# Reordering the per-step instruction plan of the attention part: query projection, query normalise and transpose, and the placement of weight transposes

A Trainium2 kernel in raw Bass, reviewed for correctness before it was run.

## The reference

~~~python
import numpy as np
import jax
import jax.numpy as jnp
def _softmax(x, axis=-1):
    return jax.nn.softmax(x, axis=axis)
def _gelu(x):
    return jax.nn.gelu(x, approximate=True)
def _silu(x):
    return jax.nn.silu(x)
def _sigmoid(x):
    return jax.nn.sigmoid(x)
def _layernorm(x, axis=-1, eps=1e-05):
    m = jnp.mean(x, axis=axis, keepdims=True)
    v = jnp.var(x, axis=axis, keepdims=True)
    return (x - m) / jnp.sqrt(v + eps)
def _scatter_add(tgt, idx, src, axis=0):
    return tgt.at[idx].add(src)
def _segment_sum(src, seg, n):
    return jax.ops.segment_sum(src, seg, n)
kernel_name = 'mk_seq_preln_d1_jaxref_r8_961147'
def setup_inputs(seed: int=0):
    np.random.seed(seed)
    _w = jnp.asarray
    def _L0_attn_setup():
        import jax, jax.numpy as jnp
        import numpy as np
        import math
        B, S, DM = (1, 256, 512)
        H, HKV, HD = (32, 8, 128)
        EPS = 1e-06
        NEG_INF = -1e+30
        def _alibi_slopes(n_heads: int) -> np.ndarray:
            start = 2 ** (-2 ** (-(math.log2(n_heads) - 3)))
            return np.array([start * start ** i for i in range(n_heads)], dtype=np.float32)
        def _rmsnorm(t, w):
            tf = t.astype(jnp.float32)
            inv = jax.lax.rsqrt(jnp.mean(tf * tf, axis=-1, keepdims=True) + EPS)
            return (tf * inv * w).astype(t.dtype)
        key = jax.random.key(seed)
        ks = jax.random.split(key, 5)
        std = 0.02
        return {'x': jax.random.normal(ks[0], (B, S, DM), dtype=jnp.float32), 'Wq': jax.random.normal(ks[1], (H * HD, DM), dtype=jnp.float32) * std, 'Wk': jax.random.normal(ks[2], (HKV * HD, DM), dtype=jnp.float32) * std, 'Wv': jax.random.normal(ks[3], (HKV * HD, DM), dtype=jnp.float32) * std, 'Wo': jax.random.normal(ks[4], (H * HD, DM), dtype=jnp.float32).T * (std / math.sqrt(2 * 32)), 'q_norm_w': jnp.ones((HD,), dtype=jnp.float32), 'k_norm_w': jnp.ones((HD,), dtype=jnp.float32)}
    _L0_attn_in = _L0_attn_setup()
    def _L0_ffn_setup():
        import jax, jax.numpy as jnp
        import numpy as np
        ALPHA = 32
        R = 16
        SCALING = ALPHA / R
        key = jax.random.key(seed)
        k1, k2, k3, k4 = jax.random.split(key, 4)
        B_, S, D = (4, 256, 512)
        H, r, O = (8, R, 512)
        x = jax.random.normal(k1, (B_, S, D), dtype=jnp.float32)
        A = jax.random.normal(k2, (H, r, D), dtype=jnp.float32) * 0.02
        Bm = jax.random.normal(k3, (H, O, r), dtype=jnp.float32) * 0.02
        Wr = jax.random.normal(k4, (H, D), dtype=jnp.float32) * 0.02
        br = jnp.zeros((H,), dtype=jnp.float32)
        return {'x': x, 'A': A, 'B': Bm, 'Wr': Wr, 'br': br}
    _L0_ffn_in = _L0_ffn_setup()
    _d = {'L0_attn_x': _L0_attn_in['x'], 'L0_attn_Wq': _L0_attn_in['Wq'], 'L0_attn_Wk': _L0_attn_in['Wk'], 'L0_attn_Wv': _L0_attn_in['Wv'], 'L0_attn_Wo': _L0_attn_in['Wo'], 'L0_attn_q_norm_w': _L0_attn_in['q_norm_w'], 'L0_attn_k_norm_w': _L0_attn_in['k_norm_w'], 'L0_ffn_A': _L0_ffn_in['A'], 'L0_ffn_B': _L0_ffn_in['B'], 'L0_ffn_Wr': _L0_ffn_in['Wr'], 'L0_ffn_br': _L0_ffn_in['br']}
    _x0 = _d['L0_attn_x']
    _d['L0_attn_x'] = jax.random.normal(jax.random.fold_in(jax.random.key(seed), 1), (2, 1024, 512), dtype=_x0.dtype)
    del _x0
    return _d
def reference(L0_attn_x, L0_attn_Wq, L0_attn_Wk, L0_attn_Wv, L0_attn_Wo, L0_attn_q_norm_w, L0_attn_k_norm_w, L0_ffn_A, L0_ffn_B, L0_ffn_Wr, L0_ffn_br):
    def _L0_attn_ref(x, Wq, Wk, Wv, Wo, q_norm_w, k_norm_w):
        import jax, jax.numpy as jnp
        import numpy as np
        import math
        B, S, DM = (1, 256, 512)
        H, HKV, HD = (32, 8, 128)
        EPS = 1e-06
        NEG_INF = -1e+30
        def _alibi_slopes(n_heads: int) -> np.ndarray:
            start = 2 ** (-2 ** (-(math.log2(n_heads) - 3)))
            return np.array([start * start ** i for i in range(n_heads)], dtype=np.float32)
        def _rmsnorm(t, w):
            tf = t.astype(jnp.float32)
            inv = jax.lax.rsqrt(jnp.mean(tf * tf, axis=-1, keepdims=True) + EPS)
            return (tf * inv * w).astype(t.dtype)
        b, s, _ = x.shape
        G = H // HKV
        q = (x @ Wq.T).reshape(b, s, H, HD).transpose(0, 2, 1, 3)
        k = (x @ Wk.T).reshape(b, s, HKV, HD).transpose(0, 2, 1, 3)
        v = (x @ Wv.T).reshape(b, s, HKV, HD).transpose(0, 2, 1, 3)
        q = _rmsnorm(q, q_norm_w)
        k = _rmsnorm(k, k_norm_w)
        qg = q.reshape(b, HKV, G, s, HD)
        scores = jnp.einsum('bkgqd,bksd->bkgqs', qg, k) / math.sqrt(HD)
        slopes = jnp.asarray(_alibi_slopes(H)).reshape(HKV, G)
        pos = jnp.arange(s, dtype=jnp.float32)
        rel = pos[None, :] - pos[:, None]
        bias = jnp.where(rel > 0, NEG_INF, slopes[:, :, None, None] * rel)
        attn = jax.nn.softmax(scores + bias[None], axis=-1)
        out = jnp.einsum('bkgqs,bksd->bkgqd', attn, v)
        out = out.reshape(b, H, s, HD).transpose(0, 2, 1, 3).reshape(b, s, H * HD)
        return out @ Wo.T
    def _L0_ffn_ref(x, A, B, Wr, br):
        import jax, jax.numpy as jnp
        import numpy as np
        ALPHA = 32
        R = 16
        SCALING = ALPHA / R
        H = A.shape[0]
        router_logits = jnp.einsum('bsd,hd->bsh', x, Wr) + br
        scores = H * jax.nn.softmax(router_logits, axis=-1)
        low = jnp.einsum('bsd,hrd->bshr', x, A)
        out = jnp.einsum('bshr,hor,bsh->bso', low, B, scores)
        return SCALING * out
    x = L0_attn_x
    x = x + _L0_attn_ref(_layernorm(x, axis=-1), L0_attn_Wq, L0_attn_Wk, L0_attn_Wv, L0_attn_Wo, L0_attn_q_norm_w, L0_attn_k_norm_w)
    x = x + _L0_ffn_ref(_layernorm(x, axis=-1), L0_ffn_A, L0_ffn_B, L0_ffn_Wr, L0_ffn_br)
    return x
_drawn_inputs = setup_inputs
def setup_inputs(seed=0):
    import zlib
    import numpy as np
    out = dict(_drawn_inputs(seed))
    spreads = {'L0_attn_q_norm_w': (1.0, 0.6), 'L0_attn_k_norm_w': (1.0, 0.6), 'L0_ffn_br': (0.0, 0.1)}
    factors = {'L0_attn_Wq': 3.269, 'L0_attn_Wk': 3.268}
    for name, (base, spread) in spreads.items():
        noise = np.random.default_rng([zlib.crc32(name.encode()), seed]).standard_normal(out[name].shape)
        drawn = base * np.exp(spread * noise) if base else spread * noise
        out[name] = jnp.asarray(drawn.astype(out[name].dtype))
    for name, factor in factors.items():
        out[name] = (out[name] * factor).astype(out[name].dtype)
    return out
~~~

## The kernel before

This version passed the check below.

Parts that the change does not touch are left out, as marked.

~~~python
import itertools
import math
from contextlib import ExitStack
import numpy as np
import concourse.bass as bass
from concourse import mybir
ALU = mybir.AluOpType
ACT = mybir.ActivationFunctionType
F32 = mybir.dt.float32
F32R = mybir.dt.float32r
P = 128
LN_EPS = 1e-5
RMS_EPS = 1e-6
NEG_INF = -1e30
LORA_SCALING = 32 / 16
BIG = 3e38
def alibi_slopes(n_heads):
    start = 2 ** (-2 ** (-(math.log2(n_heads) - 3)))
    return np.array([start * start ** i for i in range(n_heads)], dtype=np.float32)
def attention_lora_block(nc, x, Wq, Wk, Wv, Wo, q_norm_w, k_norm_w, A, B, Wr, br, out):
    NB, S, DM = x.shape
    HD = q_norm_w.shape[0]
    H = Wq.shape[0] // HD
    NG = Wk.shape[0] // HD
    G = H // NG
    NE, RK, _ = A.shape
    NT = S // P
    C = DM // P
    W512 = G * HD
    assert HD == P and W512 == 512 and DM == 512 and NE * RK == P and S == 1024
    slopes = alibi_slopes(H)
    CARRIERS = 16
    RING = 3
    LAG = RING - 1
    def q_parts(s):
        return [("q_part", s, c) for c in range(C)] + [("square_q", s)]
    def step(s, following):
        more_q = range(1, NT + 2 if following else NT)
        n = s
        turn = [("turn", "p", s - 1, j) for j in range(n)]
        value = [("values", s - 1, j) for j in range(n)]
        middle = [[turn[j + LAG], value[j]] for j in range(n - LAG)]
        last = value[max(0, n - LAG):]
        m = len(middle)
        cuts = [0, (m + 2) // 3, (2 * m + 2) // 3, m]
        part = [sum(middle[cuts[i]:cuts[i + 1]], []) for i in range(3)]
        weights = [[], [], [], []]
        if s == 0:
            weights = [[("turn", "wo", 0), ("turn", "wo", 1)], [("turn", "wo", 2)], [("turn", "wo", 3)], []]
        if following and NT - 4 <= s < NT - 2:
            weights[1] = [("turn", "wkv", s - (NT - 4))]
        if following and s == NT - 2:
            weights = [[("turn", "wq", 0)], [("turn", "wq", 1)], [("turn", "wq", 2), ("turn", "wq", 3)], []]
        plan = [("scores", s, 0)]
        plan += [("y", s - 2)] if s >= 2 else []
        plan += weights[0] + [("exp", s, 0)] + turn[:1]
        plan += [("scores", s, 1)] + turn[1:LAG] + part[0][:2] + [("exp", s, 1)] + weights[1] + part[0][2:]
        plan += [("scores", s, 2), ("invert", s, 0)] + part[1][:2] + weights[2] + [("exp", s, 2)]
        plan += [("normalise", s, 0), ("normalise", s, 1)] + part[1][2:]
        plan += [("norm_q", s + 1)] if s + 1 in more_q else []
        plan += [("scores", s, 3)] + part[2][:2] + weights[3] + [("exp", s, 3)] + part[2][2:]
        plan += [("turn", "q", s + 1)] if s + 1 in more_q else []
        q = q_parts(s + 2) if s + 2 in more_q and s + 2 < NT + 2 - (s == NT - 1) else []
        plan += q[:1] + last[:-1] + q[1:2] + [("invert", s, 1), ("normalise", s, 2), ("normalise", s, 3)] + last[-1:]
        return plan + q[2:] + ([("inv_q", s + 2)] if q else [])
    def tail(following):
        n, s = NT, NT - 1
        turn = [("turn", "p", s, j) for j in range(n)]
        value = [("values", s, j) for j in range(n)]
        pair = [[turn[j + LAG], value[j]] for j in range(n - LAG)]
        if not following:
            return [("y", NT - 2)] + turn[:LAG] + sum(pair, []) + value[n - LAG:] + [("y", NT - 1)]
        plan = [("kv", 0), ("y", NT - 2)] + turn[:LAG] + [("kv", 1)] + pair[0] + pair[1] + [("kv", 2)]
        plan += pair[2] + [("kv", 3), ("inv_k",)] + pair[3] + [("table", 0)] + pair[4] + pair[5]
        plan += value[n - 2:] + [("norm_k",)] + q_parts(NT + 1)[:2] + [("split_v",)] + q_parts(NT + 1)[2:]
        return plan + [("inv_q", NT + 1), ("turn", "k", 0), ("turn", "k", 1), ("table", 1), ("y", NT - 1), ("table", 2), ("table", 3)]
    PREPARE = ([("turn", "wkv", i) for i in range(C // 2)] + [("turn", "wq", c) for c in range(C)]
               + [("table", 0)] + [("kv", i) for i in range(NT // 2)] + [("inv_k",)] + q_parts(NT) + [("inv_q", NT)]
               + [("norm_k",), ("turn", "k", 0), ("turn", "k", 1), ("split_v",), ("norm_q", NT), ("turn", "q", NT)]
               + q_parts(NT + 1) + [("inv_q", NT + 1)] + [("table", h) for h in range(1, G)])
    GROUP = sum((step(s, True) for s in range(NT)), []) + tail(True)
    LAST_GROUP = sum((step(s, False) for s in range(NT)), []) + tail(False)
    UNIT_X, UNIT_LOW, n = {}, {}, 0
    for i in range(NT + 3):
        if i < NT:
            UNIT_X[i], n = n, n + 1
        if 0 <= i - 3 < NT:
            UNIT_LOW[i - 3], n = n, n + 1
    def signals(kind):
        return tuple(sum(x[0] == kind for x in plan) for plan in (PREPARE, GROUP, LAST_GROUP))
    q_counts = tuple(sum(x[0] == "q_part" and x[2] == C - 1 for x in plan) for plan in (PREPARE, GROUP, LAST_GROUP))
    COUNTS = {
        "turned": (3, NT, *signals("turn"), 2 * NT),
        "hi_done": (0, NT, *signals("turn"), 0),
        "lo_done": (3, NT, *signals("turn"), 2 * NT),
        "ln_stats": (0, NT, 0, 0, 0, NT), "ln_moments": (0, NT, 0, 0, 0, NT), "ln_var_eps": (0, 2, 0, 0, 0, 2),
        "ln_rstd": (0, 2, 0, 0, 0, 2), "xn_ready": (0, NT, 0, 0, 0, NT),
        "bias_ready": (0, 0, *signals("table"), 0),
        "kv_full": (0, 0, *signals("kv"), 0), "kv_squares": (0, 0, *signals("kv"), 0),
        "kv_copied": (0, 0, *signals("kv"), 0),
        "k_sum_eps": (0, 0, *signals("inv_k"), 0), "k_inv": (0, 0, *signals("inv_k"), 0),
        "k_normed": (0, 0, *signals("norm_k"), 0),
        "v_hi_done": (0, 0, *signals("split_v"), 0), "v_lo_done": (0, 0, *signals("split_v"), 0),
        "q_full": (0, 0, *q_counts, 0), "q_squares": (0, 0, *q_counts, 0), "q_sum_eps": (0, 0, *q_counts, 0),
        "q_inv": (0, 0, *q_counts, 0), "q_normed": (0, 0, *signals("norm_q"), 0),
        "s_full": (0, 0, *signals("scores"), 0), "s_max": (0, 0, *signals("scores"), 0),
        "p_exp": (0, 0, *signals("exp"), 0), "p_inv": (0, 0, *signals("invert"), 0),
        "p_ready": (0, 0, *signals("normalise"), 0),
        "o_full": (0, 0, *signals("y"), 0), "o_hi": (0, 0, *signals("y"), 0), "o_lo": (0, 0, *signals("y"), 0),
        "y_full": (0, 0, *signals("y"), 0), "y_added": (0, 0, *signals("y"), 0),
        "f_full": (0, 0, 0, 0, 0, NT), "f_max": (0, 0, 0, 0, 0, NT), "f_exp": (0, 0, 0, 0, 0, NT),
        "f_inv": (0, 0, 0, 0, 0, NT), "f_gate": (0, 0, 0, 0, 0, NT), "f_low": (0, 0, 0, 0, 0, NT),
        "f_out": (0, 0, 0, 0, 0, NT), "f_added": (0, 0, 0, 0, 0, NT),
    }
    def batch_at(name, b):
        pro, ln, prep, grp, last, ffn = COUNTS[name]
        return b * (ln + prep + (NG - 1) * grp + last + ffn) + pro
    def ln_at(name, b):
        return batch_at(name, b)
    def prepare_at(name, b):
        return batch_at(name, b) + COUNTS[name][1]
    def group_at(name, b, g):
        pro, ln, prep, grp, last, ffn = COUNTS[name]
        return batch_at(name, b) + g * grp + (ln + prep)
    def ffn_at(name, b):
        pro, ln, prep, grp, last, ffn = COUNTS[name]
        return batch_at(name, b) + (ln + prep + (NG - 1) * grp + last)
    def units(plan):
        return {x[1:]: n for n, x in enumerate(x for x in plan if x[0] == "turn")}
    def piece(s, j):
        return s * (s + 1) // 2 + j
    def follow(work, plan):
        for kind, *what in plan:
            if kind in work:
                work[kind](*what)
    with ExitStack() as ctx:
        def sb(name, shape, dt=F32):
            return ctx.enter_context(nc.sbuf_tensor(name, shape, dt))
        def psum(name, shape):
            return ctx.enter_context(nc.psum_tensor(name, shape, F32))
        def sem(name):
            return ctx.enter_context(nc.semaphore(name))
        xnT_hi = sb("xnT_hi", [P, C, S], F32R)
        xnT_lo = sb("xnT_lo", [P, C, S], F32R)
        y = sb("y", [P, NT, DM])
        wqT_hi = sb("wqT_hi", [P, C, W512], F32R)
        wqT_lo = sb("wqT_lo", [P, C, W512], F32R)
        wkvT_hi = sb("wkvT_hi", [P, C, 2 * HD], F32R)
        wkvT_lo = sb("wkvT_lo", [P, C, 2 * HD], F32R)
        woT_hi = sb("woT_hi", [P, G, DM], F32R)
        woT_lo = sb("woT_lo", [P, G, DM], F32R)
        wq_raw = sb("wq_raw", [P, G, DM])
        wkv_raw = sb("wkv_raw", [P, 2, DM])
        wo_raw = sb("wo_raw", [P, C, W512])
        kT_hi = sb("kT_hi", [P, S], F32R)
        kT_lo = sb("kT_lo", [P, S], F32R)
        v_hi = sb("v_hi", [P, NT, HD], F32R)
        v_lo = sb("v_lo", [P, NT, HD], F32R)
        rel = sb("rel", [P, S])
        bias = sb("bias", [P, G, S])
        probs = sb("probs", [P, 2, G, S])
        qn = sb("qn", [P, G, HD])
        qT_hi = sb("qT_hi", [P, 2, G, P], F32R)
        qT_lo = sb("qT_lo", [P, 2, G, P], F32R)
        pT_hi = sb("pT_hi", [P, RING, G * P], F32R)
        pT_lo = sb("pT_lo", [P, RING, G * P], F32R)
        oT_hi = sb("oT_hi", [P, G, P], F32R)
        oT_lo = sb("oT_lo", [P, G, P], F32R)
        arT = sb("arT", [P, C, P + NE])
        bT = sb("bT", [P, DM])
        ident = sb("ident", [P, P])
        slope_row = sb("slope_row", [P, H])
        minus_half = sb("minus_half", [P, NT])
        ln_eps = sb("ln_eps", [P, NT // 2])
        rms_eps = sb("rms_eps", [P, NT])
        scratch = sb("scratch", [P, CARRIERS, 1])
        wq_norm = sb("wq_norm", [P, 1])
        wk_norm = sb("wk_norm", [P, 1])
        wk_scaled = sb("wk_scaled", [P, 1])
        br_row = sb("br_row", [P, NE])
        stats = sb("stats", [P, NT, 6])
        moments = sb("moments", [P, NT, 2])
        var_eps = sb("var_eps", [P, NT])
        rstd = sb("rstd", [P, NT])
        k_sum = sb("k_sum", [P, NT])
        k_sum_eps_t = sb("k_sum_eps_t", [P, NT])
        k_inv_t = sb("k_inv_t", [P, NT])
        q_sum = sb("q_sum", [P, G])
        q_sum_eps_t = sb("q_sum_eps_t", [P, G])
        q_inv_t = sb("q_inv_t", [P, G])
        neg_max = sb("neg_max", [P, 2, G])
        p_sum = sb("p_sum", [P, 2, G])
        p_inv_t = sb("p_inv_t", [P, 2, G])
        f_neg_max = sb("f_neg_max", [P, NT])
        f_sum = sb("f_sum", [P, NT])
        f_inv_t = sb("f_inv_t", [P, NT])
        slots = probs[:].rearrange("p a h s -> p (a h) s")
        kv_raw = probs[:, 0, 0:2, :].rearrange("p a (t d) -> p (a t) d", d=2 * HD)
        k_norm = probs[:, 0, 2, :].rearrange("p (t d) -> p t d", d=HD)
        x_normed = slots[:, :, 0:DM]
        x_turned = slots[:, :, DM:2 * DM]
        low_gated = bias[:, 0, :].rearrange("p (t n) -> p t n", n=P)
        low_turned = bias[:, 1, :].rearrange("p (t n) -> p t n", n=P)
        a_raw = slots[:, 0, 0:DM]
        wr_raw = slots[0:NE, 1, 0:DM]
        b_raw = slots[:, 2, 0:DM].rearrange("p (o h r) -> p o h r", o=C, r=RK)
        f_logits, f_weights, f_gates = (
            bias[:, 2, i * NT * NE:(i + 1) * NT * NE].rearrange("p (t n) -> p t n", n=NE) for i in range(3))
        s_ps = psum("s_ps", [P, 1024])
        turn_ps = [psum(f"turn_ps{i}", [P, 512]) for i in range(RING)]
        q_ps = psum("q_ps", [P, 512])
        o_ps = psum("o_ps", [P, 512])
        y_ps = psum("y_ps", [P, 512])
        sems = {name: sem(name) for name in COUNTS}
        ident_ready = sem("ident_ready")
        rel_ready = sem("rel_ready")
        tables_ready = sem("tables_ready")
        wk_scaled_ready = sem("wk_scaled_ready")
        pool_step = sem("pool_step")
        small_loaded = sem("small_loaded")
        ffn_loaded = sem("ffn_loaded")
        x_loaded = [sem(f"x_loaded{i}") for i in range(NT // 2)]
        wkv_loaded = sem("wkv_loaded")
        wq_loaded = sem("wq_loaded")
        wo_loaded = sem("wo_loaded")
        stored = sem("stored")
        block = ctx.enter_context(nc.Block())
        def run_plans(engine, run, b, with_group=False):
            def prepared(name):
                return prepare_at(name, b) + (COUNTS[name][2] - COUNTS[name][3])
            run(PREPARE, prepared, lambda name: prepare_at(name, b), *([0] if with_group else []))
            with engine.Fori(0, NG - 1) as g:
                run(GROUP, lambda name: group_at(name, b, g), lambda name: group_at(name, b, g),
                    *([g + 1] if with_group else []))
            run(LAST_GROUP, lambda name: group_at(name, b, NG - 1), lambda name: group_at(name, b, NG - 1),
                *([NG - 1] if with_group else []))
        @block.sync
        def _(sp):
            x_v = x.rearrange("b (t p) d -> b p t d", p=P)
            out_v = out.rearrange("b (t p) d -> b p t d", p=P)
            wq_v = Wq.rearrange("(g h p) d -> g p h d", h=G, p=P)
            wk_v = Wk.rearrange("(g p) d -> g p d", p=P)
            wv_v = Wv.rearrange("(g p) d -> g p d", p=P)
            wo_v = Wo.rearrange("(c p) (g n) -> g p c n", p=P, n=W512)
            def load_wqkv(g):
                sp.dma_start(wkv_raw[:, 0, :], wk_v[g]).then_inc(wkv_loaded, 16)
                sp.dma_start(wkv_raw[:, 1, :], wv_v[g]).then_inc(wkv_loaded, 16)
                sp.dma_start(wq_raw[:], wq_v[g]).then_inc(wq_loaded, 16)
            def load_wo(g):
                sp.dma_start(wo_raw[:], wo_v[g]).then_inc(wo_loaded, 16)
            wo_turned = units(GROUP)["wo", G - 1] + 1
            def load_next(b, g, following):
                sp.wait_ge(sems["turned"], group_at("turned", b, g))
                load_wqkv(following)
                sp.wait_ge(sems["turned"], group_at("turned", b, g) + wo_turned)
                load_wo(following)
            def load_x(b):
                for i in range(NT // 2):
                    sp.dma_start(y[:, 2 * i:2 * i + 2, :], x_v[b, :, 2 * i:2 * i + 2, :]).then_inc(x_loaded[i], 16)
            def store(b):
                for t in range(NT):
                    sp.wait_ge(sems["f_added"], ffn_at("f_added", b) + t + 1)
                    sp.dma_start(out_v[b, :, t, :], y[:, t, :]).then_inc(stored, 16)
            load_x(0)
            load_wqkv(0)
# ... lines 266 to 276 left out
        def _(act):
# ... lines 278 to 286 left out
            def high(base, unit, target, source, scale=None):
                act.wait_ge(sems["turned"], base + unit + 1)
                if scale is None:
                    nc.scalar.activation(target, source, ACT.Copy).then_inc(sems["hi_done"], 1)
                else:
                    nc.scalar.activation(target, source, ACT.Copy, scale=scale).then_inc(sems["hi_done"], 1)
            with act.Fori(0, NB) as b:
# ... lines 294 to 297 left out
                def run(plan, at, start):
                    unit_of = units(plan)
                    base = start("turned")
                    def turn(what, *which):
# ... lines 302 to 312 left out
                        elif what == "wq":
                            high(base, unit, wqT_hi[:, which[0], :], bank)
                        elif what == "wo":
                            high(base, unit, woT_hi[:, which[0], :], bank)
                    def exp(s, h):
                        n = s * G + h
                        L = (s + 1) * P
# ... lines 320 to 323 left out
                    def square_q(s):
                        act.wait_ge(sems["q_full"], at("q_full") + s - 1)
                        for h in range(G):
                            last = nc.scalar.activation(qn[:, h, :], q_ps[:, h * HD:(h + 1) * HD], ACT.Square,
                                                        accum_out=q_sum[:, h:h + 1])
                        last.then_inc(sems["q_squares"], 1)
                    def kv(i):
                        act.wait_ge(sems["kv_full"], start("kv_full") + i + 1)
                        for t in range(2):
                            last = nc.scalar.activation(k_norm[:, 2 * i + t, :], s_ps[:, 512 * (i % 2) + t * 2 * HD:][:, 0:HD],
                                                        ACT.Square, accum_out=k_sum[:, 2 * i + t:2 * i + t + 1])
                        last.then_inc(sems["kv_squares"], 1)
                    def split_v():
                        act.wait_ge(sems["kv_copied"], start("kv_copied") + NT // 2)
# ... lines 338 to 340 left out
                    def values(s, j):
                        if j == s:
                            act.wait_ge(sems["o_full"], at("o_full") + s + 1)
                            nc.scalar.activation(oT_hi[:].rearrange("p h n -> p (h n)"), o_ps[:],
                                                 ACT.Copy).then_inc(sems["o_hi"], 1)
                    follow({"turn": turn, "exp": exp, "square_q": square_q, "kv": kv, "split_v": split_v,
                            "values": values}, plan)
                run_plans(act, run, b)
# ... lines 349 to 353 left out
        def _(pool):
# ... lines 355 to 375 left out
            with pool.Fori(0, NB) as b:
                layer_norm(lambda name: ln_at(name, b))
                def run(plan, at, start, g):
                    def inv_q(s):
                        n = at("q_sum_eps") + s - 2
                        pool.wait_ge(sems["q_squares"], at("q_squares") + s - 1)
# ... lines 382 to 386 left out
                    def normalise(s, h):
                        L = (s + 1) * P
# ... lines 389 to 393 left out
                    def table(h):
# ... lines 395 to 398 left out
                        nc.gpsimd.tensor_tensor(bias[:, h, :], rel[:],
                                                slope_row[:, bass.ds(g * G + h, 1)].to_broadcast((P, S)),
                                                ALU.mult).then_inc(sems["bias_ready"], 1)
                    follow({"inv_q": inv_q, "inv_k": inv_k, "normalise": normalise, "table": table}, plan)
                run_plans(pool, run, b, True)
                layer_norm(lambda name: ffn_at(name, b))
        @block.vector
        def _(dve):
# ... lines 407 to 409 left out
            for h in range(H):
                last = nc.vector.memset(slope_row[:, h:h + 1], float(slopes[h]))
            last.then_inc(tables_ready, 1)
            dve.wait_ge(small_loaded, 48)
            carriers = itertools.count()
# ... lines 415 to 439 left out
            def low(base, unit, target, source, high, scale=None):
                dve.wait_ge(sems["hi_done"], base + unit + 1)
                if scale is None:
                    nc.vector.tensor_tensor(target, source, high.bitcast(F32), ALU.subtract).then_inc(sems["lo_done"], 1)
                else:
                    nc.vector.scalar_tensor_tensor(target, source, scale, high.bitcast(F32), ALU.mult,
                                                   ALU.subtract).then_inc(sems["lo_done"], 1)
            with dve.Fori(0, NB) as b:
# ... lines 448 to 456 left out
                def run(plan, at, start):
                    unit_of = units(plan)
                    base = start("hi_done")
                    def turn(what, *which):
# ... lines 461 to 476 left out
                        elif what == "wq":
                            low(base, unit, wqT_lo[:, which[0], :], bank, wqT_hi[:, which[0], :])
                        elif what == "wo":
                            low(base, unit, woT_lo[:, which[0], :], bank, woT_hi[:, which[0], :])
                    def scores(s, h):
                        n = s * G + h
                        L = (s + 1) * P
# ... lines 484 to 486 left out
                        alone()
                        at_col = 512 * (h % 2) if L <= 512 else 0
                        nc.vector.tensor_tensor_reduce(
                            out=probs[:, s % 2, h, 0:L], in0=s_ps[:, at_col:at_col + L], in1=bias[:, h, S - L:S],
                            scale=-1.0, scalar=BIG, op0=ALU.add, op1=ALU.min,
                            accum_out=neg_max[:, s % 2, h:h + 1]).then_inc(sems["s_max"], 1)
                    def invert(s, i):
                        n = s * G + 2 * i + 1
                        dve.wait_ge(sems["p_exp"], at("p_exp") + n + 1)
                        nc.vector.reciprocal(p_inv_t[:, s % 2, 2 * i:2 * i + 2],
                                             p_sum[:, s % 2, 2 * i:2 * i + 2]).then_inc(sems["p_inv"], 1)
                    def norm_q(s):
                        dve.wait_ge(sems["q_inv"], at("q_inv") + s - 1)
                        nc.vector.tensor_tensor(qn[:], q_ps[:].rearrange("p (h d) -> p h d", h=G),
# ... lines 501 to 523 left out
                    def add_y(s):
                        dve.wait_ge(sems["y_full"], at("y_full") + s + 1)
                        nc.vector.tensor_tensor(y[:, s, :], y_ps[:], y[:, s, :], ALU.add).then_inc(sems["y_added"], 1)
                    follow({"turn": turn, "scores": scores, "invert": invert, "norm_q": norm_q, "kv": kv, "norm_k": norm_k,
                            "split_v": split_v, "values": values, "y": add_y}, plan)
                run_plans(dve, run, b)
                def fat(name):
                    return ffn_at(name, b)
                def y_ready(t):
                    if t == 0:
# ... lines 534 to 567 left out
        def _(pe):
            def turn(base, unit, sources, start_free=None):
# ... lines 570 to 572 left out
                for i, source in enumerate(sources):
                    last = nc.tensor.transpose(turn_ps[unit % RING][0:source.shape[1], i * width:(i + 1) * width],
                                               source, ident[0:width, 0:width])
                last.then_inc(sems["turned"], 1)
            def split_product(target, pairs, start=True, stop=True):
                for i, ((a_hi, a_lo), (b_hi, b_lo)) in enumerate(pairs):
                    for k, (a, m) in enumerate(((a_hi, b_hi), (a_hi, b_lo), (a_lo, b_hi))):
                        last = nc.tensor.matmul(target, a, m, start=start and i == 0 and k == 0,
                                                stop=stop and i == len(pairs) - 1 and k == 2)
                return last
            pe.wait_ge(ident_ready, 1)
            pe.wait_ge(ffn_loaded, 16 * (2 + C))
# ... lines 585 to 587 left out
            with pe.Fori(0, NB) as b:
# ... lines 589 to 592 left out
                def run(plan, at, start, g):
# ... lines 594 to 596 left out
                    def turn_what(what, *which):
# ... lines 598 to 615 left out
                        elif what == "wq":
                            if which[0] == 0:
                                pe.wait_ge(wq_loaded, 16 * ready)
                            sources = [wq_raw[:, h, which[0] * P:(which[0] + 1) * P] for h in range(G)]
                        elif what == "wo":
                            if which[0] == 0:
                                pe.wait_ge(wo_loaded, 16 * (ready if plan is LAST_GROUP else ready - 1))
                            sources = [wo_raw[:, c, which[0] * P:(which[0] + 1) * P] for c in range(C)]
                        turn(base, unit, sources)
                    def q_part(s, c):
                        if c == 0:
                            if plan is PREPARE and s == NT:
                                pe.wait_ge(sems["lo_done"], base + unit_of["wq", C - 1] + 1)
                            elif plan is GROUP and s == NT:
                                pe.wait_ge(sems["lo_done"], base + unit_of["wq", C - 1] + 1)
                            if not (plan is PREPARE and s == NT):
                                pe.wait_ge(sems["q_normed"], at("q_normed") + s - 1)
                        tok = slice(s % NT * P, (s % NT + 1) * P)
                        last = split_product(q_ps[:], [((xnT_hi[:, c, tok], xnT_lo[:, c, tok]), (wqT_hi[:, c, :], wqT_lo[:, c, :]))],
                                             start=c == 0, stop=c == C - 1)
                        if c == C - 1:
                            last.then_inc(sems["q_full"], 1)
                    def scores(s, h):
                        L = (s + 1) * P
                        n = s * G + h
                        if h == 0 and s == 0:
                            pe.wait_ge(sems["lo_done"], base)
                        elif h == 0:
# ... lines 644 to 648 left out
                        for c in range(0, L, 512):
                            w = min(512, L - c)
                            at_col = 512 * (h % 2) if L <= 512 else c
                            last = split_product(s_ps[:, at_col:at_col + w],
                                                 [((qT_hi[:, s % 2, h, :], qT_lo[:, s % 2, h, :]),
                                                   (kT_hi[:, c:c + w], kT_lo[:, c:c + w]))])
                        last.then_inc(sems["s_full"], 1)
                    def kv(i):
                        if i == 0 and plan is PREPARE:
                            pe.wait_ge(sems["lo_done"], base + unit_of["wkv", C // 2 - 1] + 1)
                        elif i == 0:
# ... lines 660 to 662 left out
                        for t in range(2):
                            tok = slice((2 * i + t) * P, (2 * i + t + 1) * P)
                            col = 512 * (i % 2) + t * 2 * HD
                            last = split_product(s_ps[:, col:col + 2 * HD],
                                                 [((xnT_hi[:, c, tok], xnT_lo[:, c, tok]), (wkvT_hi[:, c, :], wkvT_lo[:, c, :]))
                                                  for c in range(C)])
                        last.then_inc(sems["kv_full"], 1)
                    def values(s, j):
                        if s == 0:
                            pe.wait_ge(sems["v_lo_done"], at("v_lo_done"))
                        r = piece(s, j) % RING
                        pe.wait_ge(sems["lo_done"], base + unit_of["p", s, j] + 1)
                        last = split_product(o_ps[:], [((v_hi[:, j, :], v_lo[:, j, :]), (pT_hi[:, r, :], pT_lo[:, r, :]))],
                                             start=j == 0, stop=j == s)
                        if j == s:
                            last.then_inc(sems["o_full"], 1)
                    def y_product(s):
                        pe.wait_ge(sems["o_lo"], at("o_lo") + s + 1)
                        if s == 0:
                            pe.wait_ge(sems["lo_done"], base + unit_of["wo", G - 1] + 1)
                        else:
                            pe.wait_ge(sems["y_added"], at("y_added") + s)
                        split_product(y_ps[:], [((oT_hi[:, h, :], oT_lo[:, h, :]), (woT_hi[:, h, :], woT_lo[:, h, :]))
                                                for h in range(G)]).then_inc(sems["y_full"], 1)
                    follow({"turn": turn_what, "q_part": q_part, "scores": scores, "kv": kv, "values": values,
                            "y": y_product}, plan)
                run_plans(pe, run, b, True)
                def fat(name):
                    return ffn_at(name, b)
                for i in range(NT + 4):
                    if i < NT:
                        pe.wait_ge(sems["xn_ready"], fat("xn_ready") + i + 1)
                        turn(fat("lo_done"), UNIT_X[i], [x_normed[:, i, c * P:(c + 1) * P] for c in range(C)])
                    if 0 <= i - 1 < NT:
# ... lines 697 to 700 left out
                        for c in range(C):
                            last = nc.tensor.matmul((q_ps, o_ps)[t % 2][:, 0:P + NE], x_turned[:, t, c * P:(c + 1) * P],
                                                    arT[:, c, :], start=c == 0, stop=c == C - 1)
                        last.then_inc(sems["f_full"], 1)
                    if 0 <= i - 3 < NT:
                        t = i - 3
# ... lines 707 to 714 left out
_INS = ["L0_attn_x", "L0_attn_Wq", "L0_attn_Wk", "L0_attn_Wv", "L0_attn_Wo", "L0_attn_q_norm_w", "L0_attn_k_norm_w",
        "L0_ffn_A", "L0_ffn_B", "L0_ffn_Wr", "L0_ffn_br"]
def kernel(**inputs):
# ... lines 718 to 721 left out
    for name in _INS:
        a = np.ascontiguousarray(inputs[name])
        arrays[f"in_{name}"] = a
        args.append(nc.dram_tensor(f"in_{name}", a.shape, mybir.dt.from_np(a.dtype), kind="ExternalInput").ap())
    shape = inputs["L0_attn_x"].shape
    args.append(nc.dram_tensor("out_0", shape, F32, kind="ExternalOutput").ap())
    attention_lora_block(nc, *args)
    return run_bass_kernel_spmd(nc, [arrays], core_ids=[0]).results[0]["out_0"]
~~~

## The change

Each step of the plan interleaves score products, softmax, value products and preparation of coming query blocks, so that the tensor engine always has independent work. The change moves the normalise and transpose of the next query block to the front of the step. It then spreads the four projection pieces of the block after that through the step, instead of bunching them at the end. The output-weight transposes of step 0 are spread out in the same way. All engines follow the same plan and unit numbers are derived from it, so the semaphore counts should adjust by themselves.

~~~diff
--- before.py
+++ after.py
@@ -45,25 +45,25 @@
         cuts = [0, (m + 2) // 3, (2 * m + 2) // 3, m]
         part = [sum(middle[cuts[i]:cuts[i + 1]], []) for i in range(3)]
         weights = [[], [], [], []]
         if s == 0:
-            weights = [[("turn", "wo", 0), ("turn", "wo", 1)], [("turn", "wo", 2)], [("turn", "wo", 3)], []]
+            weights = [[("turn", "wo", 0)], [], [("turn", "wo", 1)], [("turn", "wo", 2), ("turn", "wo", 3)]]
         if following and NT - 4 <= s < NT - 2:
             weights[1] = [("turn", "wkv", s - (NT - 4))]
         if following and s == NT - 2:
             weights = [[("turn", "wq", 0)], [("turn", "wq", 1)], [("turn", "wq", 2), ("turn", "wq", 3)], []]
+        q = q_parts(s + 2) if s + 2 in more_q and s < NT - 1 else []
+        norm_q = [("norm_q", s + 1)] if s + 1 in more_q else []
+        turn_q = [("turn", "q", s + 1)] if s + 1 in more_q else []
         plan = [("scores", s, 0)]
         plan += [("y", s - 2)] if s >= 2 else []
-        plan += weights[0] + [("exp", s, 0)] + turn[:1]
-        plan += [("scores", s, 1)] + turn[1:LAG] + part[0][:2] + [("exp", s, 1)] + weights[1] + part[0][2:]
-        plan += [("scores", s, 2), ("invert", s, 0)] + part[1][:2] + weights[2] + [("exp", s, 2)]
+        plan += weights[0] + [("exp", s, 0)] + turn[:1] + norm_q
+        plan += [("scores", s, 1)] + turn[1:LAG] + turn_q + part[0][:2] + [("exp", s, 1)] + weights[1] + part[0][2:] + q[:1]
+        plan += [("scores", s, 2), ("invert", s, 0)] + part[1][:2] + q[1:2] + weights[2] + [("exp", s, 2)]
         plan += [("normalise", s, 0), ("normalise", s, 1)] + part[1][2:]
-        plan += [("norm_q", s + 1)] if s + 1 in more_q else []
-        plan += [("scores", s, 3)] + part[2][:2] + weights[3] + [("exp", s, 3)] + part[2][2:]
-        plan += [("turn", "q", s + 1)] if s + 1 in more_q else []
-        q = q_parts(s + 2) if s + 2 in more_q and s + 2 < NT + 2 - (s == NT - 1) else []
-        plan += q[:1] + last[:-1] + q[1:2] + [("invert", s, 1), ("normalise", s, 2), ("normalise", s, 3)] + last[-1:]
-        return plan + q[2:] + ([("inv_q", s + 2)] if q else [])
+        plan += [("scores", s, 3)] + part[2][:2] + [("exp", s, 3)] + part[2][2:] + last[:-1] + q[2:3]
+        plan += [("invert", s, 1), ("normalise", s, 2), ("normalise", s, 3)] + last[-1:] + q[3:]
+        return plan + weights[3] + ([("inv_q", s + 2)] if q else [])
     def tail(following):
         n, s = NT, NT - 1
         turn = [("turn", "p", s, j) for j in range(n)]
         value = [("values", s, j) for j in range(n)]
~~~

## The check

The check is the build for the chip, then a run in the instruction-level simulator with its race detector on. The run must end, and the outputs must be finite and agree with the reference within bounds. The ways it can end:

A. it passes
B. a data race: two accesses to the same memory (SBUF, PSUM or DRAM) that nothing orders, a PSUM bank conflict among them
C. a semaphore race: a wait that different increments can meet, or an increment or clear that is not ordered with a wait and can change what the wait sees
D. deadlock or hang: instructions wait on each other for ever, whether the build finds the cycle, the simulator stops, or the run times out
E. NaN or inf turns up in an output or on the way
F. wrong values: finite, but they differ from the reference by more than the check allows
G. a read of memory that was never written or still holds another tile's data, or an access out of bounds
H. the build refuses the kernel: no space, an operand or instruction that the hardware rules do not allow, or a check of the builder such as low-precision accumulation
I. the chip stops the program with an error

## The review, before the run

Only `step` changes. Every engine walks its plan in order, so the risk is an item that waits for something standing later in the same plan, or a buffer reuse whose order came from the old positions.

**Query chain, ordinary steps.** `norm_q(s+1)` now precedes `scores(s,1)`. It waits on `q_inv`, produced by `inv_q(s+1)` at the end of step s-1, or by PREPARE or the tail for s = 0. `q_part(s+2,0)` waits on `q_normed` at `+ s + 1`, which the `norm_q` earlier in the same step meets. Safe.

**qn.** The PE transposes it in `turn q s+1`. `square_q(s+2)` overwrites it only after `q_full`, which comes later in PE order. Safe.

**q_ps, q_sum, q_inv_t.** The chain `q_full`, `q_squares`, `q_inv`, `q_normed`, next `q_part` is unbroken. Safe.

**qT_hi, qT_lo.** `turn q s+1` fills half `(s+1) % 2` while `scores(s, 1..3)` read half `s % 2`. The last readers of the filled half, `scores(s-1, *)`, precede it on the PE. Safe.

**pT ring, turn_ps ring, o_ps, oT, probs.** The relative order of the p turn, value, y and scores items is kept, and the `turn_ps` ring goes by the unit numbers, which follow the new plan. Safe.

**wo.** The four transposes end with step 0 and `y(0)` is in step 2. `wo_turned = units(GROUP)["wo", G - 1] + 1` follows the new plan. Safe.

**Counts.** The numbers of turn, q, scores and other items per plan are unchanged, so the totals in `COUNTS` and the bases hold. The rewritten guard `s < NT - 1` matches the old one for the group plan (q at s = 0..6). In the last group `more_q` already stops it.

**wq, step NT-2 = 6 of GROUP.** This place deserves the least trust. There `q = q_parts(8)`, the first query block of the next group, which needs the new `wqT`. The weights list for this step is unchanged: `[[("turn", "wq", 0)], [("turn", "wq", 1)], [("turn", "wq", 2), ("turn", "wq", 3)], []]`. The PE's `q_part(8, 0)` still executes, for `plan is GROUP and s == NT`, `pe.wait_ge(sems["lo_done"], base + unit_of["wq", C - 1] + 1)`. So it waits for all four wq pieces before its first product.

In the old plan `q[:1]` stood after `scores(s,3)` and `exp(s,3)`, behind `weights[2]`. In the new plan it ends the line of `scores(s,1)`, while `weights[2]` comes after `q[1:2]` on the next line.

Unit numbers: steps 0 to 5 hold 5, 2, 3, 4, 6 and 7 turns, so step 6 starts at unit 27. Its order is:
- wq0 = 27, p0 = 28, p1 = 29, q7 = 30
- p2 = 31, wq1 = 32, p3 = 33
- then `q_part(8,0)`
- only later p4 = 34, wq2 = 35, wq3 = 36

The wait therefore asks for base + 37. The PE has issued 34 turns, so the DVE can bring `lo_done` to base + 34 at most. In this plan only `low` increments it, once per transpose, and each needs `hi_done`, which needs `turned` from the PE.

The PE is waiting for a transpose that stands behind the wait in its own stream. The DVE then stops at `scores(6,2)` for `s_full`, the ACT at its next turn, and the Pool at `normalise(6,0)` for `p_inv`. Nothing else can release them. This happens on the first trip of the group loop, g = 0, b = 0.

No race turned up in steps 0 to 5 that would be reported earlier. Numerics, shapes and operands are untouched.

A 1%, B 2%, C 1%, D 94%, E 0.3%, F 0.7%, G 0.5%, H 0.3%, I 0.2%.

Forecast: D.

## The result

The version deadlocked.

~~~text
DeadlockException: Deadlock detected!
simulate(): machine quiescent with 12 timeline(s) still parked — deadlock:
  core 0 I-1379: parked on SemWait { wait: SyncWait { sync_type: semaphore, id: 125, ant_name: Some("p_inv"), wait_mode: sem_ge_reg, wait_value: None, wait_reg: Some("Pool_tmp_1376") }, receive_overhead_ns: 35 }
  core 0 I-1380: parked on DeviceAcquire { device: Engine { engine: Pool, component: WAIT_STAGE }, role: OTHER, parts: DeviceParts { mask: 65535, mode: 0 } }
  core 0 I-1382: parked on DeviceAcquire { device: Engine { engine: Pool, component: WAIT_STAGE }, role: OTHER, parts: DeviceParts { mask: 65535, mode: 0 } }
  core 0 I-2221: parked on SemWait { wait: SyncWait { sync_type: semaphore, id: 122, ant_name: Some("s_full"), wait_mode: sem_ge_reg, wait_value: None, wait_reg: Some("DVE_tmp_2218") }, receive_overhead_ns: 7 }
  core 0 I-2222: parked on DeviceAcquire { device: Engine { engine: DVE, component: WAIT_STAGE }, role: OTHER, parts: DeviceParts { mask: 65535, mode: 0 } }
  core 0 I-2224: parked on DeviceAcquire { device: Engine { engine: DVE, component: WAIT_STAGE }, role: OTHER, parts: DeviceParts { mask: 65535, mode: 0 } }
  core 0 I-2226: parked on DeviceAcquire { device: Engine { engine: DVE, component: WAIT_STAGE }, role: OTHER, parts: DeviceParts { mask: 65535, mode: 0 } }
  core 0 I-4089: parked on SemWait { wait: SyncWait { sync_type: semaphore, id: 102, ant_name: Some("lo_done"), wait_mode: sem_ge_reg, wait_value: None, wait_reg: Some("PE_tmp_4086") }, receive_overhead_ns: 12 }
  core 0 I-5729: parked on SemWait { wait: SyncWait { sync_type: semaphore, id: 100, ant_name: Some("turned"), wait_mode: sem_ge_reg, wait_value: None, wait_reg: Some("SP_tmp_67") }, receive_overhead_ns: 0 }
  core 0 I-5817: parked on DeviceAcquire { device: Engine { engine: DVE, component: WAIT_STAGE }, role: OTHER, parts: DeviceParts { mask: 65535, mode: 0 } }
  core 0 I-618: parked on SemWait { wait: SyncWait { sync_type: semaphore, id: 100, ant_name: Some("turned"), wait_mode: sem_ge_reg, wait_value: None, wait_reg: Some("Activation_tmp_615") }, receive_overhead_ns: 8 }
  core 0 I-620: parked on DeviceAcquire { device: Engine { engine: Activation, component: WAIT_STAGE }, role: OTHER, parts: DeviceParts { mask: 65535, mode: 0 } }
  Core 0: PE waits for DVE, DVE waits for PE.
  The program has branches, so an instruction said to be still to come may never run.
[cut]
~~~

## The repair

A later version passed the same check. Against the failing version:

~~~diff
--- before.py
+++ after.py
@@ -48,26 +48,27 @@
         if s == 0:
             weights = [[("turn", "wo", 0)], [], [("turn", "wo", 1)], [("turn", "wo", 2), ("turn", "wo", 3)]]
         if following and NT - 4 <= s < NT - 2:
             weights[1] = [("turn", "wkv", s - (NT - 4))]
         if following and s == NT - 2:
             weights = [[("turn", "wq", 0)], [("turn", "wq", 1)], [("turn", "wq", 2), ("turn", "wq", 3)], []]
         q = q_parts(s + 2) if s + 2 in more_q and s < NT - 1 else []
         norm_q = [("norm_q", s + 1)] if s + 1 in more_q else []
         turn_q = [("turn", "q", s + 1)] if s + 1 in more_q else []
+        now = [[], [], q[:2], q[2:]] if s == NT - 2 else [q[:1], q[1:2], q[2:3], q[3:]]
         plan = [("scores", s, 0)]
         plan += [("y", s - 2)] if s >= 2 else []
         plan += weights[0] + [("exp", s, 0)] + turn[:1] + norm_q
-        plan += [("scores", s, 1)] + turn[1:LAG] + turn_q + part[0][:2] + [("exp", s, 1)] + weights[1] + part[0][2:] + q[:1]
-        plan += [("scores", s, 2), ("invert", s, 0)] + part[1][:2] + q[1:2] + weights[2] + [("exp", s, 2)]
+        plan += [("scores", s, 1)] + turn[1:LAG] + turn_q + part[0][:2] + [("exp", s, 1)] + weights[1] + part[0][2:] + now[0]
+        plan += [("scores", s, 2), ("invert", s, 0)] + part[1][:2] + now[1] + weights[2] + [("exp", s, 2)]
         plan += [("normalise", s, 0), ("normalise", s, 1)] + part[1][2:]
-        plan += [("scores", s, 3)] + part[2][:2] + [("exp", s, 3)] + part[2][2:] + last[:-1] + q[2:3]
-        plan += [("invert", s, 1), ("normalise", s, 2), ("normalise", s, 3)] + last[-1:] + q[3:]
+        plan += [("scores", s, 3)] + part[2][:2] + [("exp", s, 3)] + part[2][2:] + last[:-1] + now[2]
+        plan += [("invert", s, 1), ("normalise", s, 2), ("normalise", s, 3)] + last[-1:] + now[3]
         return plan + weights[3] + ([("inv_q", s + 2)] if q else [])
     def tail(following):
         n, s = NT, NT - 1
         turn = [("turn", "p", s, j) for j in range(n)]
         value = [("values", s, j) for j in range(n)]
         pair = [[turn[j + LAG], value[j]] for j in range(n - LAG)]
         if not following:
             return [("y", NT - 2)] + turn[:LAG] + sum(pair, []) + value[n - LAG:] + [("y", NT - 1)]
         plan = [("kv", 0), ("y", NT - 2)] + turn[:LAG] + [("kv", 1)] + pair[0] + pair[1] + [("kv", 2)]
~~~

## Which parts matter

Each of these was run through the same check:

- only the part of the repair at lines 57 to 57 (from `plan = [("scores", s, 0)]`) of the failing version: deadlocked, as before

## Why

**The lines.** Two parts of the new `step` collide at `s == NT - 2`, which is 6, in `GROUP`. The `scores(s, 1)` line now ends in `q[:1]`. The next line places `q[1:2]` before `weights[2]`. The weights list of that step is unchanged, so `weights[2]` still holds `("turn", "wq", 2)` and `("turn", "wq", 3)`.

Here `q` is `q_parts(8)`, the first query block of the next group. For it the PE runs `pe.wait_ge(sems["lo_done"], base + unit_of["wq", C - 1] + 1)` under `plan is GROUP and s == NT`. That one wait, at `c == 0`, covers all four wq pieces.

**The arithmetic.** Steps 0 to 5 hold 5, 2, 3, 4, 6 and 7 turns, 27 in all. In step 6 the turns before the wait are wq0 = 27, p0 = 28, p1 = 29, q7 = 30, p2 = 31, wq1 = 32 and p3 = 33. After the wait come p4 = 34, wq2 = 35 and wq3 = 36. The wait asks for base + 37, while only 34 turns of this group have been issued. Each `lo_done` of this plan follows a `hi_done`, which follows a `turned` from the PE, so the count stops at base + 34.

**The message.** In plan order the items stand as `q_part(8, 0)`, `scores(6, 2)`, `invert(6, 0)`, p4, `values(5, 2)`, `q_part(8, 1)`, wq2, wq3.
- The PE waits at the first of these on `lo_done`.
- The DVE reaches `scores(6, 2)` and waits on `s_full`, which the PE signals only after its wait.
- The Pool waits on `p_inv`, which the DVE gives in `invert(6, 0)`, after `scores(6, 2)`.
- The ACT waits on `turned` for p4, which the PE has not issued.

These four semaphores are the ones in the dump, and its summary reads "PE waits for DVE, DVE waits for PE." The DVE does not owe anything it could still do: the transposes that would raise `lo_done` lie behind the wait in the PE's own stream.

`PREPARE` is free of this, since its wq turns precede `q_parts(NT)`. `LAST_GROUP` has no such block, since `more_q` ends at 7. Every trip of `GROUP` has the fault, so the first one stops.

**The repair.** `now` gives step 6 the slices `[[], [], q[:2], q[2:]]`. The two early places become empty, and the pieces move behind `scores(6, 3)`. That line comes after `weights[2]`, so wq3 has been issued before the wait. p5 takes unit 37, and the wait for base + 37 can be met. This is a cure: the wait, which orders the reads of the new `wqT`, is unchanged. In all other steps `now` equals the old slices.

The definition of `now` alone was run and deadlocked as before, which is expected because nothing used it. The lines that use `now[0]` and `now[1]` remove the early pieces. Those that use `now[2]` and `now[3]` put the pieces back later. None of the diff is unrelated to the fault. The uses without the definition were not run.

**Not settled.** The dump prints no wait values or trip numbers, so the step and trip rest on the count above. The `turned` wait of SP belongs to lines partly left out; it is not needed for the cycle. Other changes, such as moving all four wq turns ahead of `q[:1]`, were not run.

## On a chip

The kernel would hang on a chip as well, because the PE waits for a count that only its own later transposes can raise, and the code has no other source for it. This rests on the code and on the Trainium skill's page "Debugging Trainium Hangs", which gives an unsatisfiable set of semaphore waits as a cause of kernel hangs. No run on a chip is shown.

## The review in hindsight

The review's forecast and cause were right, and the deciding step was to ask what the moved `q_part` needs in the one step where it belongs to the next group. It noted that the wait "waits for all four wq pieces before its first product". It then listed the units and set base + 37 against 34 issued turns.

The four stalls it predicted were the PE on `lo_done`, the DVE on `s_full` at `scores(6,2)`, the ACT at its next turn, and the Pool on `p_inv`. All four match the dump by engine and semaphore; the dump names no step. It did not place SP, which the dump also shows parked on `turned`; that does not touch the argument.

The statement that this is the first trip, "g = 0, b = 0", is sound from the code, since every `GROUP` trip contains the same order. The dump itself prints no trip.

## What to carry to other kernels

When every engine follows one shared plan, moving an item earlier hangs the kernel if an increment that its wait needs depends on work that now stands behind the wait in the same engine's order. Check each step with special contents separately, here the step that prepares the next group's weights. A wait computed from unit numbers follows the new plan's numbering, but it does not move the producers in front of the wait. Number the items up to the wait and compare with the value it asks for.
